# A change to a kernel

A Trainium2 kernel in raw Bass. Each change is traced through the code before it is run; then its result is given, and at the end why.

## The inputs

The reference program's inputs, by name, type and shape:

~~~text
L0_attn_hidden_states: float32 [4, 256, 256]
L0_attn_position_ids: int32 [4, 256]
L0_attn_q_w: float32 [256, 256]
L0_attn_k_w: float32 [256, 256]
L0_attn_v_w: float32 [256, 256]
L0_attn_o_w: float32 [256, 256]
L0_attn_W1: float32 [32, 8, 8]
L0_attn_b1: float32 [32, 1, 8]
L0_attn_ttt_norm_weight: float32 [32, 8]
L0_attn_ttt_norm_bias: float32 [32, 8]
L0_attn_ttt_lr_weight: float32 [32, 1, 256]
L0_attn_ttt_lr_bias: float32 [32, 1]
L0_attn_learnable_token_idx: float32 [16]
L0_attn_post_norm_weight: float32 [256]
L0_attn_post_norm_bias: float32 [256]
L0_ffn_router_gate: float32 [8, 256]
L0_ffn_expert_gate_up: float32 [8, 256, 256]
L0_ffn_expert_down: float32 [8, 128, 256]
~~~

## The kernel

This version passes the check below. Parts that the changes do not touch are left out, as marked.

~~~python
import concourse.bass as bass
from concourse import mybir
from contextlib import ExitStack
F32 = mybir.dt.float32
U32 = mybir.dt.uint32
ALU = mybir.AluOpType
ACT = mybir.ActivationFunctionType
AX = mybir.AxisListType
P = 128
B, L, HS = 4, 256, 256
NH, HD, K = 32, 8, 16
NG = 8
GT = L // NG
KC = HS // P
HH = P // HD
C1 = HD + 1
NE, NI = 8, 128
NF = 2 * B
NS = NF * NE // 2
SLOTS = [0, 3, 5, 5, 5, 5, 5, 4]
SMALL_WIDTHS = dict(ident=P, gam_row=HS, w0=C1 * HD, gam=HD, bet=HD, lrb=1, lti=K, inv=K, bet_row=HS, iota=NE, bmask=4,
                    cmask=4, mask_tok=GT, mask_last=GT, post_w=KC, post_b=KC, sel=P)
SMALL, SMALL_N = {}, 0
# ... lines 24 to 26 left out
EARLY_N = SMALL["bet_row"][0]
EPS, EPS_IN = 1e-6, 1e-5
F32R = mybir.dt.float32r
TOP = 0xFFFFF000
BR = P + 1
RT = NH + NE
def build(nc, x_bt_d, small_d, wkv_d, wq_d, wlrt_d, gup_d, down_d, wo_d, out_d):
    wblk_d = nc.dram_tensor("w_blocks", [B * KC * BR, P], F32, kind="Internal")
    with ExitStack() as ctx:
        def sb(name, shape, dt=F32):
            return ctx.enter_context(nc.sbuf_tensor(name, shape, dt))
        def sem(name):
            return ctx.enter_context(nc.semaphore(name))
        bank = [ctx.enter_context(nc.psum_tensor(f"bank{i}", [P, 512], F32)) for i in range(8)]
# ... lines 41 to 50 left out
        def part(name):
            a, n = SMALL[name]
            return small[:, a:a + n]
        ident, bmask, cmask, mask_tok, mask_last, iota, inv, lti = (
            part(k) for k in ("ident", "bmask", "cmask", "mask_tok", "mask_last", "iota", "inv", "lti"))
# ... lines 56 to 83 left out
        KP = sb("KP", [P, 2, C1, GT])
        KT = sb("KT", [P, 2, GT, C1])
        QP = sb("QP", [P, 2, GT, HD])
# ... lines 87 to 92 left out
        T = sb("T", [P, 5, HD * K])
        S = sb("S", [P, 3, K])
# ... lines 95 to 99 left out
        W = bank[3][:, P:P + HD * C1]
# ... lines 101 to 106 left out
        A = sb("A", [P, 2, 4, KC * B * GT])
# ... lines 108 to 119 left out
        G = sb("G", [P, NF, HS])
        pe_warm = sb("pe_warm", [P, 256])
        warm = sb("warm", [P, 2 * NG + 2])
        xqb = sb("xqb", [P, 2, B, HS])
        zc = x_bt[:, :, :].rearrange("p (u b) c -> p u (b c)", u=2)
        yn = xn[:, :, :].rearrange("p (u b) c -> p u b c", u=2)
        biasr = xn[0:4, :, :].rearrange("p (u b) c -> p u (b c)", u=2)
        x_tok = xkT[:, :, :, :].rearrange("p k j t -> p (k j t)").rearrange("p (f c) -> p f c", c=HS)
        zsq = wkv[:, :, :, :].rearrange("p w k c -> p w (k c)")
        zg = sb("zg", [P, 2, 512])
        zv = sb("zv", [P, 2, 64])
        zs = sb("zs", [P, 2, 64])
        zr = sb("zr", [P, 2, 64])
        o = zg
        ostat = sb("ostat", [P, B, 6])
        omv = sb("omv", [P, B, 2])
# ... lines 136 to 138 left out
        def flat(a):
            return a.rearrange("p a b c -> p (a b c)") if len(a.shape) == 4 else a.rearrange("p a b -> p (a b)")
        sgpad_flat = sgpad[:, :, :, :, :].rearrange("p r h b d -> p (r h b d)")
        gup = (sgpad_flat, flat(G[:, :, :]))
        tops = (flat(x_bt[:, :, :]), flat(A[:, :, :, :]), xn_top[:, :])
        splits = [(gup[0], flat(gup_hi[:, 0]), flat(gup_lo[:, 0])), (gup[1], flat(gup_hi[:, 1]), flat(gup_lo[:, 1])),
                  (flat(xnT[:, :, :, :]), flat(xn_hi[:, :, :, :]), flat(xn_lo[:, :, :, :]))]
        names = """keys0 warm x_0 x_a x_b small small2 wkv wq wlrt gup0 gup1 down wo xt
            dve0 pool0 var std rin xn0 xn xnT xnTc kch kchc qch qchc eta etaT sig wt
            pair0k pair0 pair0T rows rowsc xqb rmax onehot gap s12 wx tok kts
            zero_w zero_d top hi split queries pair pair_done targets sc scored mask masked chain vrc rstd sg w wrow w_saved w_loaded b_saved
            sgT sgp z0 z zc gu gact h hTp hT y g
            zg zv zs zr orow post0 ov os yn yTp yTa yTv o res fin out"""
        S_ = {n: sem("s_" + n) for n in names.split()}
        ROWS = slice(0, P)
        block = ctx.enter_context(nc.Block())
        def f_bank(f):
            return (2, 6, 4, 5, 3, 7, 0, 1)[f]
        @block.sync
        def _(sp):
            sp.dma_start(x_bt[0:P // 2, 0, :], x_bt_d[0:P // 2, 0, :]).then_inc(S_["x_0"], 16)
            sp.dma_start(small[:, 0:EARLY_N], small_d[:, 0:EARLY_N]).then_inc(S_["small"], 16)
            sp.dma_start(x_bt[:, 1:4, :], x_bt_d[:, 1:4, :]).then_inc(S_["x_a"], 16)
            sp.dma_start(x_bt[:, 4:8, :], x_bt_d[:, 4:8, :]).then_inc(S_["x_b"], 16)
            sp.dma_start(wq[:, :, :], wq_d).then_inc(S_["wq"], 16)
            for k in range(KC):
                sp.dma_start(gup[k], gup_d[:, k]).then_inc(S_[f"gup{k}"], 16)
            sp.wait_ge(S_["zero_w"], 1)
            sp.dma_start(bass.AP(wblk_d, 0, [[P, P], [BR * P, B * KC], [1, P]]), wblk[:, 0, :, :]).then_inc(S_["zero_d"], 16)
            sp.dma_start(down[:, :, :], down_d).then_inc(S_["down"], 16)
            sp.dma_start(wo[:, :, :], wo_d).then_inc(S_["wo"], 16)
            sp.wait_ge(S_["zero_d"], 16)
            def save_w(j):
                sp.wait_ge(S_["wrow"], j + 1)
                if j:
                    sp.wait_ge(S_["w_loaded"], 16 * j)
                sp.dma_start(bass.AP(wblk_d, 0, [[HD * P + HD, P], [P, HD], [1, HD]]),
                             wrow[:, 0:HD * HD].rearrange("p (c d) -> p c d", d=HD)).then_inc(S_["w_saved"], 16)
            def load_w(j):
                sp.wait_ge(S_["w_saved"], 16 * (j + 1))
                if j >= 2:
                    sp.wait_ge(S_["z0"], j - 1)
                sp.dma_start(wblk[:, j % 2, :, :],
                             bass.AP(wblk_d, 0, [[P, P], [BR * P, B * KC], [1, P]])).then_inc(S_["w_loaded"], 16)
            def save_b(j):
                if j:
                    sp.wait_ge(S_["b_saved"], 64 * j)
                else:
                    sp.wait_ge(S_["xnT"], 5)
                for b in range(B):
                    sp.dma_start(biasr[j % 4:j % 4 + 1, j // 4, :].rearrange("p (h b d) -> p b h d", b=B, d=HD)[:, b],
                                 wrow[b * NH:b * NH + NH, HD * HD:]).then_inc(S_["b_saved"], 16)
            save_w(0)
            load_w(0)
            save_b(0)
            for j in range(NG):
                if j + 1 < NG:
                    save_w(j + 1)
                if j + 1 < NG:
                    load_w(j + 1)
                if j + 1 < NG:
                    save_b(j + 1)
                if j == 7:
                    sp.wait_ge(S_["sc"], 4 * NG)
                    sp.dma_start(x_tok[:, :, :], x_bt_d).then_inc(S_["xt"], 16)
            for f in range(0, NF, 2):
                sp.wait_ge(S_["fin"], f + 2)
                sp.dma_start(out_d[:, f:f + 2, :], G[:, f:f + 2, :]).then_inc(S_["out"], 16)
            sp.wait_ge(S_["out"], 16 * NF // 2)
        @block.gpsimd
        def _(pool):
            mask_bc = mask[:, :].unsqueeze(1).broadcast_to([P, KC * B, GT])
            def mask_scores(j, i):
                pool.wait_ge(S_["scored"], 4 * j + i)
                scores = A[:, j % 2, i - 1, :].rearrange("p (h t) -> p h t", t=GT)
                pool.tensor_tensor(scores, scores, mask_bc, ALU.mult).then_inc(S_["masked"], 1)
# ... lines 215 to 218 left out
            n = [2]
            def link(ins):
                n[0] += 1
                ins.then_inc(S_["pool0"], 1)
                pool.wait_ge(S_["pool0"], n[0])
            def centre(full, tree, m):
                v = full.rearrange("p (m d) -> p m d", d=HD)
                t4 = tree.rearrange("p (m d) -> p m d", d=4)
                link(pool.tensor_tensor(t4, v[:, :, 0:4], v[:, :, 4:8], ALU.add))
                link(pool.tensor_tensor(t4[:, :, 0:2], t4[:, :, 0:2], t4[:, :, 2:4], ALU.add))
                link(pool.tensor_tensor(t4[:, :, 0:1], t4[:, :, 0:1], t4[:, :, 1:2], ALU.add))
                link(pool.tensor_scalar(t4[:, :, 0:1], t4[:, :, 0:1], -1.0 / HD, 0.0, ALU.mult, ALU.add))
                return pool.tensor_tensor(v, v, t4[:, :, 0:1].broadcast_to([P, m, HD]), ALU.add)
# ... lines 232 to 234 left out
            def normalise_input(first, end, count):
                pool.wait_ge(S_["rin"], count)
                for j in range(first, end):
                    pool.tensor_scalar(xn[:, j, :], x_bt[:, j, :], mv[:, j, 0:1], rstd_in[:, j:j + 1],
                                       ALU.subtract, ALU.mult).then_inc(S_["xn"], 1)
            def bias_targets(j):
                pool.wait_ge(S_["pair_done"] if j else S_["pair0T"], j or 1)
                if j:
                    pool.tensor_copy(KT[:, j % 2, :, 0:HD], KP[:, j % 2, 0:HD, :].rearrange("p c t -> p t c")).then_inc(S_["kts"], 1)
                q = QP[:, j % 2, :, :]
                pool.tensor_tensor(q, q, gb[:, :].unsqueeze(1).broadcast_to([P, GT, HD]), ALU.add).then_inc(S_["targets"], 1)
            def masked_queries(j):
                pool.wait_ge(S_["qchc"], 2 + 2 * (j // 4))
                if j >= 2:
                    pool.wait_ge(S_["sc"], 4 * (j - 1))
                for h in range(4):
                    pool.tensor_scalar(xqm[:, j % 2, :, :, h, :], xqT[:, :, :, GT * j:GT * j + GT],
                                       cmask[:, h:h + 1], 0.0, ALU.mult, ALU.add).then_inc(S_["queries"], 1)
            def hidden_product(i):
                pool.wait_ge(S_["gact"], 3 * (i + 1))
                if i >= 2:
                    pool.wait_ge(S_["hTp"], i - 1)
                pool.tensor_tensor(hh[:, i % 2, :, :], gate[:, i % 2, :, :], upw[:, i % 2, :, :],
                                   ALU.mult).then_inc(S_["h"], 1)
            def half_scale(u):
                for k in range(2):
                    pool.wait_ge(S_["zc"], 4 * u + 4)
                    if u:
                        pool.wait_ge(S_["yn"], 2 * (k + 1))
                    pool.tensor_tensor(zg[:, k, :].rearrange("p (b c) -> p b c", c=HS),
                                       zc[:, u, 512 * k:512 * k + 512].rearrange("p (b c) -> p b c", c=HS),
                                       gam_row.unsqueeze(1).broadcast_to([P, 2, HS]), ALU.mult).then_inc(S_["zg"], 1)
            def pad_grads(j):
                pool.wait_ge(S_["sgT"], j + 1)
                if j >= 2:
                    pool.wait_ge(S_["z"], 2 * (j - 1))
                for hf in range(KC):
                    heads = slice(HH * hf, HH * hf + HH)
                    pool.tensor_tensor(sgpad[:, j % 2, heads, :, :],
                                       sgT[:, :].rearrange("p (h d) -> p h d", d=HD)[:, heads].unsqueeze(2)
                                       .broadcast_to([P, HH, B, HD]),
                                       bmask.unsqueeze(1).unsqueeze(3).broadcast_to([P, HH, B, HD]),
                                       ALU.mult).then_inc(S_["sgp"], 1)
            def residual(f):
                pool.wait_ge(S_["yn"], 2 * B)
                pool.wait_ge(S_["res"], f + 1)
                pool.tensor_tensor(G[:, f, :], G[:, f, :], x_tok[:, f, :], ALU.add).then_inc(S_["fin"], 1)
            def lower_half(n):
                full, hi, lo = splits[n]
                pool.wait_ge(S_["hi"], n + 1)
                pool.tensor_tensor(lo.bitcast(F32R), full, hi, ALU.subtract).then_inc(S_["split"], 1)
            def lower_tiles(first, end):
                pool.wait_ge(S_["hi"], 3)
                pool.tensor_tensor(xn_lo[:, :, first:end, :].bitcast(F32R), xnT[:, :, first:end, :], xn_hi[:, :, first:end, :],
                                   ALU.subtract).then_inc(S_["split"], 1)
            def score_masks():
                pool.wait_ge(S_["tok"], 1)
                link(pool.tensor_scalar(mask2[:, :], mask_last, tok[:, K - 1:K], 0.0, ALU.mult, ALU.add))
                link(pool.tensor_tensor(mask[:, :].rearrange("p (m t) -> p m t", t=K),
                                        mask_tok.rearrange("p (m t) -> p m t", t=K),
                                        tok[:, :].unsqueeze(1).broadcast_to([P, 2, K]), ALU.mult))
                link(pool.tensor_tensor(mask[:, :], mask[:, :], mask2[:, :], ALU.add))
            def routes():
                pool.wait_ge(S_["rmax"], 1)
                pool.tensor_tensor(gap[:, :], mx[:, :, 0], mx[:, :, 1], ALU.subtract).then_inc(S_["gap"], 1)
            def route_weights():
                pool.wait_ge(S_["onehot"], 2)
                pool.wait_ge(S_["s12"], 2)
                for k in range(2):
                    link(pool.tensor_tensor(oh[:, k, :, :], oh[:, k, :, :],
                                            s12[:, k, :].unsqueeze(2).broadcast_to([P, NF, NE]), ALU.mult))
                pool.tensor_tensor(wexp[:, :, :], oh[:, 0, :, :], oh[:, 1, :, :], ALU.add).then_inc(S_["wx"], 1)
            bias_targets(0)
            normalise_input(1, 4, 2)
            normalise_input(4, 8, 3)
            bias_targets(1)
            pool.wait_ge(S_["small2"], 16)
            score_masks()
            lower_half(0)
            lower_half(1)
            masked_queries(0)
            lower_tiles(0, 2)
            routes()
            masked_queries(1)
            route_weights()
            lower_tiles(2, NG)
            for i in range(1, 5):
                mask_scores(0, i)
            def query_bias(n):
                pool.wait_ge(S_["rowsc"], 4)
                for i in range(n, n + 2):
                    rows = xqb[:, i // B, i % B, :]
                    pool.tensor_tensor(rows, rows, bet_row, ALU.add).then_inc(S_["xqb"], 1)
            def first_half_rows():
                for k in range(2):
                    pool.wait_ge(S_["zr"], k + 1)
                    pool.wait_ge(S_["zg"], k + 1)
                    rows = o[:, k, :].rearrange("p (a d) -> p a d", d=HD)
                    link(pool.tensor_tensor(rows, rows, zr[:, k, :].unsqueeze(2).broadcast_to([P, 64, HD]), ALU.mult))
                    pool.wait_ge(S_["xqb"], 2 * B)
                    pool.tensor_tensor(o[:, k, :], o[:, k, :],
                                       xqb[:, 0, 2 * k:2 * k + 2, :].rearrange("p b c -> p (b c)"), ALU.add).then_inc(S_["orow"], 1)
            slot = 0
            for j in range(1, NG):
                slots = list(range(slot, slot + SLOTS[j]))
                slot += SLOTS[j]
                if j == 1:
                    hidden_product(slots.pop(0))
                    pad_grads(0)
                else:
                    pad_grads(j - 1)
                    hidden_product(slots.pop(0))
                mask_scores(j, 1)
                if j > 1:
                    mask_scores(j, 2)
                    hidden_product(slots.pop(0))
                else:
                    hidden_product(slots.pop(0))
                    mask_scores(j, 2)
                mask_scores(j, 3)
                hidden_product(slots.pop(0))
                mask_scores(j, 4)
                if j + 1 < NG:
                    masked_queries(j + 1)
                    bias_targets(j + 1)
                if 1 < j < 6:
                    query_bias(2 * (j - 2))
                if j == 5:
                    half_scale(0)
                for i in slots:
                    hidden_product(i)
                if j == 6:
                    first_half_rows()
            pad_grads(NG - 1)
            half_scale(1)
            pool.wait_ge(S_["xt"], 16)
            for f in range(NF):
                residual(f)
        @block.scalar
        def _(act):
# ... lines 375 to 378 left out
            def input_std(n, first, end):
                act.wait_ge(S_["var"], n + 1)
                if n == 0:
                    act.wait_ge(S_["dve0"], 3)
                act.activation(std_in[:, first:end], mv[:, first:end, 1], ACT.Sqrt,
                               bias=eps_in[:, 0:1]).then_inc(S_["std"], 1)
            def xn_out0():
                act.wait_ge(S_["xnT"], 1)
                act.copy(xnT[:, :, 0, :], bank[4][:, 0:KC * P].rearrange("p (k t) -> p k t", k=KC)).then_inc(S_["xnTc"], 1)
            def xn_out(banks, count, first, end):
                for k in range(KC):
                    act.wait_ge(S_["xnT"], count + k)
                    act.copy(xnT[:, k, first:end, :].rearrange("p j t -> p (j t)"),
                             bank[banks[k]][:, 0:P * (end - first)]).then_inc(S_["xnTc"], 1)
            def keys_out(n, banks, first, end):
                for hf in range(KC):
                    act.wait_ge(S_["kch"], 2 * n + hf + 1)
                    act.copy(xkT[:, hf, first:end, :].rearrange("p j t -> p (j t)"),
                             bank[banks[hf]][:, P * (first % 4):P * (first % 4) + P * (end - first)]).then_inc(S_["kchc"], 1)
            def queries_out(u):
                for hf in range(KC):
                    act.wait_ge(S_["qch"], 2 * u + hf + 1)
                    act.copy(xqT[:, hf, :, P * u:P * u + P].rearrange("p b (j t) -> p j b t", t=GT),
                             bank[hf][:, :].rearrange("p (j b t) -> p j b t", j=4, b=B)).then_inc(S_["qchc"], 1)
            def rates(n, first, end):
                act.wait_ge(S_["etaT"], n + 1)
                if n == 0:
                    act.wait_ge(S_["small"], 16)
                act.activation(sig[:, GT * first:GT * end], eta[:, GT * first:GT * end], ACT.Sigmoid,
                               bias=lrb).then_inc(S_["sig"], 1)
            def query_rows(u):
                for i in range(2 * u, 2 * u + 2):
                    act.wait_ge(S_["rows"], i + 1)
                    act.copy(xqb[:, u, :, P * (i % 2):P * (i % 2) + P],
                             bank[4 + 2 * (i % 2)][:, :].rearrange("p (b c) -> p b c", b=B)).then_inc(S_["rowsc"], 1)
            def high_half(n):
                act.wait_ge(S_["top"], n + 1)
                act.copy(splits[n][1].bitcast(F32R), tops[n]).then_inc(S_["hi"], 1)
            def scores_out(j, i):
                act.wait_ge(S_["sc"], 4 * j + i)
                act.activation(A[:, j % 2, i - 1, :], bank[2][:, 0:256], ACT.Identity,
                               bias=one[:, 0:1]).then_inc(S_["scored"], 1)
            def step_std(n):
                act.wait_ge(S_["vrc"], n + 1)
                act.activation(sv[:, 0, :], sxx[:, :], ACT.Sqrt, bias=eps[:, 0:1], scale=1.0 / HD).then_inc(S_["rstd"], 1)
                act.activation(sv[:, 1, :], sxx[:, :], ACT.Identity, bias=eps[:, 0:1], scale=1.0 / HD).then_inc(S_["rstd"], 1)
            def expert_slot(i):
                f, e = divmod(i, 4)
                if i < NS:
                    bk = bank[4 + i % 2][:, :].rearrange("p (e g i) -> p e g i", e=2, g=2)
                    act.wait_ge(S_["gu"], i + 1)
                    if i >= 2:
                        act.wait_ge(S_["h"], i - 1)
                    act.activation(gate[:, i % 2, :, :], bk[:, :, 0, :], ACT.Silu).then_inc(S_["gact"], 1)
                    for r in range(2):
                        act.activation(upw[:, i % 2, r, :], bk[:, r, 1, :], ACT.Copy,
                                       scale=wexp[:, f, 2 * e + r:2 * e + r + 1]).then_inc(S_["gact"], 1)
                if 1 <= i <= NS:
                    act.wait_ge(S_["hTp"], i)
                    if i >= 3:
                        act.wait_ge(S_["y"], i - 2)
                    act.copy(hT[:, (i - 1) % 2, :, :].rearrange("p e t -> p (e t)"), bank[6][:, 0:2 * P]).then_inc(S_["hT"], 1)
                if i >= 5 and e == 1:
                    act.wait_ge(S_["y"], i - 1)
                    act.activation(G[:, f - 1, :], bank[7][:, 0:HS], ACT.Silu).then_inc(S_["g"], 1)
            def preload_sqrt(n):
                act.activation(warm[:, n:n + 1], eps[:, :], ACT.Sqrt)
            def half_out(u):
                if u:
                    act.wait_ge(S_["zv"], 2)
                views = (zsq.rearrange("p w (k h d) -> p (w k) h d", k=2, d=HD),
                         x_bt[:, 4 * u:4 * u + 4, :].rearrange("p b (h d) -> p b h d", d=HD))
                for view, func in zip(views, (ACT.Square, ACT.Copy)):
                    for k in range(2):
                        if func == ACT.Square:
                            act.wait_ge(S_["z"], 8 * u + 6 + k + 1)
                        act.activation(view[:, :, HH * k:HH * k + HH, :].rearrange("p b h d -> p h b d"),
                                       bank[k][:, :].rearrange("p (h b d) -> p h b d", b=B, d=HD), func
                                       ).then_inc(S_["zc"], 1)
            def norm_z(u):
                for k in range(2):
                    act.wait_ge(S_["zv"], 2 * u + k + 1)
                    act.activation(zs[:, k, :], zv[:, k, :], ACT.Sqrt, bias=eps[:, 0:1], scale=1.0 / HD).then_inc(S_["zs"], 1)
            def norm_o(u):
                for k in range(2):
                    act.wait_ge(S_["ov"], 2 * u + k + 1)
                    act.activation(osd[:, 2 * k:2 * k + 2], omv[:, 2 * k:2 * k + 2, 1], ACT.Sqrt,
                                   bias=eps[:, 0:1]).then_inc(S_["os"], 1)
            def post_rows(f):
                act.wait_ge(S_["yTp"], f + 1)
                for k in range(KC):
                    act.activation(yT[:, f // B, k, :, f % B, :],
                                   bank[f_bank(f)][:, P * k:P * k + P].rearrange("p (j t) -> p j t", t=GT), ACT.Identity,
                                   scale=post_w[:, k:k + 1], bias=post_b[:, k:k + 1]).then_inc(S_["yTa"], 1)
            input_std(0, 0, 1)
            xn_out0()
            rates(0, 0, 1)
            preload_sqrt(0)
            input_std(1, 1, 4)
            step_std(0)
            input_std(2, 4, 8)
            xn_out((2, 4), 2, 1, 4)
# ... lines 481 to 486 left out
            rates(1, 1, NG)
            preload_sqrt(1)
            high_half(2)
            query_rows(0)
# ... lines 491 to 505 left out
            for j in range(1, NG):
# ... lines 507 to 509 left out
                if j == 1:
                    scores_out(1, 1)
                    expert_slot(slots.pop(0))
                    scores_out(1, 2)
                else:
                    preload_sqrt(2 * j)
                    scores_out(j, 1)
                    step_std(2 * j)
                    scores_out(j, 2)
                    if j == 4:
                        half_out(0)
                    if j == 6:
                        norm_z(0)
                    if j == 7:
                        norm_o(0)
# ... lines 525 to 528 left out
                    scores_out(j, 4)
                if j > 1:
                    preload_sqrt(2 * j + 1)
                    step_std(2 * j + 1)
                if j == 4:
                    scores_out(j, 4)
                for i in slots:
                    expert_slot(i)
            act.wait_ge(S_["small2"], 16)
            expert_slot(NS)
            expert_slot(NS + 1)
            preload_sqrt(0)
            half_out(1)
            norm_z(1)
            norm_o(1)
            post_rows(4)
            post_rows(5)
        @block.vector
        def _(v):
            n0 = [0]
            def link(ins, semaphore=S_["dve0"], count=n0):
                count[0] += 1
                ins.then_inc(semaphore, 1)
                v.wait_ge(semaphore, count[0])
            link(v.memset(eps_in[:, :], EPS_IN))
            link(v.memset(eps[:, :], EPS))
            link(v.memset(one[:, :], 1.0))
            def input_stats(sem_name, first, end):
                v.wait_ge(S_[sem_name], 16 if first else 32)
                for j in range(first, end):
                    ins = v.bn_stats(stats[:, j, :], x_bt[:, j, :])
                link(ins)
                for j in range(first, end):
                    ins = v.bn_aggr(mv[:, j, :], stats[:, j, :])
                ins.then_inc(S_["var"], 1)
            def input_rstd(n, first, end):
                v.wait_ge(S_["std"], n + 1)
                v.reciprocal(rstd_in[:, first:end], std_in[:, first:end]).then_inc(S_["rin"], 1)
# ... lines 567 to 586 left out
            def token_rates():
                link(v.tensor_tensor(tok[:, :], inv, lti, ALU.add))
                link(v.tensor_scalar(tok[:, :], tok[:, :], 0.0, None, ALU.max))
                v.tensor_scalar(ntok[:, :], tok[:, K - 1:K], -1.0 / HD, None, ALU.mult).then_inc(S_["tok"], 1)
                v.wait_ge(S_["tok"], 1)
            rows_out = bank[7][:, 0:NG * RT].rearrange("p (j e) -> p j e", e=RT)
            def rates_to_pairs(n, first, end):
                v.wait_ge(S_["eta"], n + 1)
                v.transpose(eta[:, GT * first:GT * end].rearrange("p (j t) -> p j t", t=GT),
                            rows_out[:, first:end, 0:NH]).then_inc(S_["etaT"], 1)
            def keys_by_token(ring, rows):
                return v.transpose(KT[:, ring, :, 0:HD].rearrange("p t c -> p c t"), rows.rearrange("p (h c) -> p c h", c=HD))
            def keys_by_channel(ring, rows):
                return v.transpose(KP[:, ring, 0:HD, :], rows.rearrange("p (h c) -> p c h", c=HD))
            def targets_by_token(ring, rows):
                return v.transpose(QP[:, ring, :, :].rearrange("p t c -> p c t"), rows.rearrange("p (h c) -> p c h", c=HD))
            def group_to_pairs(ring, bk):
                keys_by_channel(ring, bk[:, 0:256])
                return targets_by_token(ring, bk[:, 256:512])
            def route_choices():
# ... lines 607 to 619 left out
                for k in range(2):
                    v.tensor_tensor(oh[:, k, :, :], iota.unsqueeze(1).broadcast_to([P, NF, NE]),
                                    mif[:, :, k:k + 1].broadcast_to([P, NF, NE]), ALU.is_equal).then_inc(S_["onehot"], 1)
            OPS = 17
            def minibatch(j, ring, m, fill, last=False):
# ... lines 625 to 705 left out
            def upper_half(n):
                if n < 2:
                    v.wait_ge(S_[f"gup{n}"], 16)
                else:
                    v.wait_ge(S_["xnTc"], 5)
                if n == 0:
                    v.wait_ge(S_["xn"], 7)
                full = splits[n][0]
                v.tensor_scalar(tops[n].bitcast(U32), full.bitcast(U32), TOP, None, ALU.bitwise_and).then_inc(S_["top"], 1)
            def group(j, ring, fills=lambda m, i: None, last=False):
                def next_pairs(i):
                    if i == 0 and not last:
                        v.wait_ge(S_["pair"], j + 1)
                        first = isinstance(j, int) and j == 1
                        group_to_pairs(1 - ring, bank[5 if first else 2]).then_inc(S_["pair_done"], 1)
                    fills(0, i)
                minibatch(j, ring, 0, next_pairs)
                minibatch(j, ring, 1, lambda i: fills(1, i), last)
                gradients_out(j)
            def gradients_out(j):
                if not isinstance(j, int) or j:
                    v.wait_ge(S_["sgp"], 2 * j)
                v.transpose(sgT[:, :].rearrange("p (h d) -> p d h", d=HD),
                            sgb[:, :, :].rearrange("p d t -> p (d t)")).then_inc(S_["sgT"], 1)
            def half_variance(u):
                for k in range(2):
                    v.wait_ge(S_["zc"], 4 * u + 2)
                    v.tensor_reduce(zv[:, k, :], zsq[:, k, :].rearrange("p (a d) -> p a d", d=HD), AX.X,
                                    ALU.add).then_inc(S_["zv"], 1)
            def first_half_factors():
                for k in range(2):
                    v.wait_ge(S_["zs"], k + 1)
                    v.reciprocal(zr[:, k, :], zs[:, k, :]).then_inc(S_["zr"], 1)
            def row_stats(k):
                for b in range(2):
                    ins = v.bn_stats(ostat[:, 2 * k + b, :], o[:, k, HS * b:HS * b + HS])
                link(ins, S_["post0"], post_count)
                for b in range(2):
                    ins = v.bn_aggr(omv[:, 2 * k + b, :], ostat[:, 2 * k + b, :])
                ins.then_inc(S_["ov"], 1)
            def first_half_stats():
                for k in range(2):
                    v.wait_ge(S_["orow"], k + 1)
                    row_stats(k)
            def second_half_rows(k):
                p0 = post_count
                v.wait_ge(S_["zs"], 3 + k)
                link(v.reciprocal(zr[:, k, :], zs[:, k, :]), S_["post0"], p0)
                v.wait_ge(S_["zg"], 3 + k)
                link(v.tensor_tensor(o[:, k, :].rearrange("p (a d) -> p a d", d=HD),
                                     zg[:, k, :].rearrange("p (a d) -> p a d", d=HD),
                                     zr[:, k, :].unsqueeze(2).broadcast_to([P, 64, HD]), ALU.mult), S_["post0"], p0)
                link(v.tensor_tensor(o[:, k, :], o[:, k, :],
                                     xqb[:, 1, 2 * k:2 * k + 2, :].rearrange("p b c -> p (b c)"), ALU.add), S_["post0"], p0)
                row_stats(k)
            def post_rows(f):
                v.wait_ge(S_["yTp"], f + 1)
                for k in range(KC):
                    v.tensor_scalar(yT[:, f // B, k, :, f % B, :],
                                    bank[f_bank(f)][:, P * k:P * k + P].rearrange("p (j t) -> p j t", t=GT),
                                    post_w[:, k:k + 1], post_b[:, k:k + 1], ALU.mult, ALU.add).then_inc(S_["yTv"], 1)
            def half_normalise(u, k):
                v.wait_ge(S_["os"], 2 * u + k + 1)
                link(v.reciprocal(ors[:, 2 * k:2 * k + 2], osd[:, 2 * k:2 * k + 2]), S_["post0"], post_count)
                for b in range(2):
                    i = 2 * k + b
                    v.tensor_scalar(yn[:, u, i, :], o[:, k, HS * b:HS * b + HS], omv[:, i, 0:1], ors[:, i:i + 1],
                                    ALU.subtract, ALU.mult).then_inc(S_["yn"], 1)
            def gate_rows(first, end):
                for f in range(first, end):
                    v.wait_ge(S_["o"], f + 1)
                    v.wait_ge(S_["g"], f + 1)
                    v.tensor_tensor(G[:, f, :], bank[f_bank(f)][:, 256:512], G[:, f, :], ALU.mult).then_inc(S_["res"], 1)
            post_count = [0]
            def first_fills(i):
# ... lines 781 to 792 left out
            def second_fills(i):
                if i == 0:
                    v.wait_ge(S_["pair"], 1)
                    group_to_pairs(1, bank[6]).then_inc(S_["pair_done"], 1)
                elif i == 1:
                    upper_half(0)
                    upper_half(1)
                    upper_half(2)
                else:
                    rates_to_pairs(1, 1, NG)
# ... lines 803 to 810 left out
            def routes_and_rates(m, i):
                if (m, i) == (0, 1):
                    route_choices()
                    v.wait_ge(S_["sig"], 2)
# ... lines 815 to 818 left out
            def first_half_a(m, i):
                if (m, i) == (0, 1):
                    half_variance(0)
                if (m, i) == (1, 1):
                    first_half_factors()
            def first_half_b(m, i):
                if (m, i) == (0, 1):
                    first_half_stats()
                if (m, i) == (1, 1):
                    half_normalise(0, 0)
                    half_normalise(0, 1)
            group(6, 0, first_half_a)
            group(7, 1, first_half_b, last=True)
            v.wait_ge(S_["small2"], 16)
            for f in range(4):
                post_rows(f)
            half_variance(1)
            gate_rows(0, 2)
            second_half_rows(0)
            second_half_rows(1)
            half_normalise(1, 0)
            half_normalise(1, 1)
            post_rows(6)
            post_rows(7)
            gate_rows(2, NF)
        @block.tensor
        def _(pe):
            pe.wait_ge(S_["warm"], 1)
            for _ in range(7):
                pe.matmul(bank[2][:, 0:256], pe_warm[:, 0:P], pe_warm[:, :], start=True, stop=True)
            pe.wait_ge(S_["small"], 16)
            def xn_channels(banks, first, end):
                for k in range(KC):
                    for j in range(first, end):
                        pe.wait_ge(S_["xn"], j)
                        ins = pe.transpose(bank[banks[k]][:, P * (j - first):P * (j - first) + P], xn[:, j, P * k:P * k + P], ident)
                    ins.then_inc(S_["xnT"], 1)
            def channels(w, banks, u, name, first=0, end=4):
                for hf in range(KC):
                    for k in range(KC):
                        ins = pe.matmul(bank[banks[hf]][:, P * first:P * end], w[:, k, P * hf:P * hf + P],
                                        xnT[:, k, 4 * u + first:4 * u + end, :].rearrange("p j t -> p (j t)"),
                                        start=(k == 0), stop=(k == KC - 1))
                    ins.then_inc(S_[name], 1)
            def rates(first, end):
                for j in range(first, end):
                    for k in range(KC):
                        ins = pe.matmul(bank[7][:, RT * j:RT * j + RT], xnT[:, k, j, :], wlrt[:, k, :],
                                        start=(k == 0), stop=(k == KC - 1))
                ins.then_inc(S_["eta"], 1)
            def pair_rows(j, bk):
                for hf in range(KC):
                    pe.transpose(bk[:, P * hf:P * hf + P], xkT[:, hf, j, :], ident)
                return target_rows(j, bk[:, 256:512])
            def target_rows(j, rows):
                for k in range(KC):
                    ins = pe.matmul(rows, xnT[:, k, j, :], wt[:, k, :], start=(k == 0), stop=(k == KC - 1))
                return ins
            def key_rows(j, rows):
                for k in range(KC):
                    ins = pe.matmul(rows, xnT[:, k, j, :], wk[:, k, :], start=(k == 0), stop=(k == KC - 1))
                return ins
            def tile(j, i):
                bk = bank[2]
                if i == 1 and 1 < j < NG - 1:
                    pe.wait_ge(S_["pair_done"], j + 1)
                elif i == 1 and j == 0:
                    pe.wait_ge(S_["xnTc"], 5)
                else:
                    pe.wait_ge(S_["scored"], 4 * j + max(i - 1, 0))
                if i == 0:
                    pair_rows(j + 1, bk).then_inc(S_["pair"], 1)
                else:
                    q = i - 1
                    pe.wait_ge(S_["queries"], 4 * (j + 1))
                    for hf in range(KC):
                        for b in range(B):
                            ins = pe.matmul(bk[32 * b:32 * b + 32, P * hf:P * hf + P],
                                            xkT[32 * q:32 * q + 32, hf, j, GT * b:GT * b + GT],
                                            xqm[32 * q:32 * q + 32, j % 2, hf, b, :, :].rearrange("p h t -> p (h t)"),
                                            start=True, stop=True)
                    ins.then_inc(S_["sc"], 1)
            def query_rows(u):
                pe.wait_ge(S_["qchc"], 2 * (u + 1))
                if u:
                    pe.wait_ge(S_["rowsc"], 2)
                else:
                    pe.wait_ge(S_["xnTc"], 5)
                    pe.wait_ge(S_["pair_done"], 1)
                for hf in range(KC):
                    for b in range(B):
                        ins = pe.transpose(bank[4 + 2 * hf][:, P * b:P * b + P], xqT[:, hf, b, P * u:P * u + P], ident)
                    ins.then_inc(S_["rows"], 1)
            def expert_slot(i):
                if i < NS:
                    f, e = divmod(i, 4)
                    if i >= 2:
                        pe.wait_ge(S_["gact"], 3 * (i - 1))
                    else:
                        pe.wait_ge(S_["rowsc"], 4)
                        pe.wait_ge(S_["pair_done"], 2)
                        pe.wait_ge(S_["split"], 3)
                        pe.wait_ge(S_["hi"], 3)
                    if i == 8:
                        pe.wait_ge(S_["split"], 4)
                    terms = [(x, w, k) for k in range(KC) for x, w in ((xn_hi, gup_hi), (xn_hi, gup_lo), (xn_lo, gup_hi))]
                    for n, (x, w, k) in enumerate(terms):
                        ins = pe.matmul(bank[4 + i % 2][:, :], x[:, k, f, :].bitcast(F32R),
                                        w[:, k, 2 * e:2 * e + 2, :].rearrange("p e i -> p (e i)").bitcast(F32R),
                                        start=(n == 0), stop=(n == len(terms) - 1))
                    ins.then_inc(S_["gu"], 1)
                if 1 <= i <= NS:
                    pe.wait_ge(S_["h"], i)
                    if i >= 2:
                        pe.wait_ge(S_["hT"], i - 1)
                    for r in range(2):
                        ins = pe.transpose(bank[6][:, P * r:P * r + P], hh[:, (i - 1) % 2, r, :], ident)
                    ins.then_inc(S_["hTp"], 1)
                if i >= 2:
                    f, e = divmod(i - 2, 4)
                    pe.wait_ge(S_["hT"], i - 1)
                    if i == 2:
                        pe.wait_ge(S_["wx"], 1)
                        pe.wait_ge(S_["down"], 16)
                    if e == 0 and f:
                        pe.wait_ge(S_["g"], f)
                    for r in range(2):
                        ins = pe.matmul(bank[7][:, 0:HS], hT[:, i % 2, r, :], down[:, 2 * e + r, :],
                                        start=(e == 0 and r == 0), stop=(e == 3 and r == 1))
                    ins.then_inc(S_["y"], 1)
            def group_start(j):
                pe.wait_ge(S_["w_loaded"], 16 * (j + 1))
                if j == 0:
                    pe.wait_ge(S_["qchc"], 4)
                if j == 4:
                    pe.wait_ge(S_["zc"], 4)
                rows_j = slice(32 * (j % 4), 32 * (j % 4) + 32)
                for hf in range(KC):
                    for b in range(B):
                        ins = pe.matmul(bank[hf][rows_j, :].rearrange("p (h b d) -> p h b d", b=B, d=HD)[:, :, b, :],
                                        xqT[:, hf, b, GT * j:GT * j + GT], wblk[:, j % 2, KC * b + hf, :],
                                        start=(b == 0), stop=False, skip_group_check=True)
                ins.then_inc(S_["z0"], 1)
            def group_end(j):
                pe.wait_ge(S_["masked"], 4 * (j + 1))
                rows_j = slice(32 * (j % 4), 32 * (j % 4) + 32)
                for h in range(NH):
                    hf, r = divmod(h, HH)
                    q, c = r // 4, GT * (4 * hf + r % 4)
                    if r == 0:
                        pe.wait_ge(S_["sgp"], 2 * j + hf + 1)
                    ins = pe.matmul(bank[hf][rows_j, 4 * HD * r:4 * HD * r + 4 * HD], A[:, j % 2, q, c:c + GT],
                                    sgpad[:, j % 2, h, :, :].rearrange("p b d -> p (b d)"),
                                    start=False, stop=(j % 4 == 3 and r == HH - 1), skip_group_check=True)
                    if r == HH - 1:
                        ins.then_inc(S_["z"], 1)
            def half_bias(u):
                pe.wait_ge(S_["small2"], 16)
                pe.wait_ge(S_["b_saved"], 256 * (u + 1))
                for k in range(2):
                    pe.matmul(bank[k][:, :], sel, biasr[:, u, 512 * k:512 * k + 512],
                              start=False, stop=False, skip_group_check=True)
            def post_channels(f):
                pe.wait_ge(S_["yn"], f + 1)
                if f == 4:
                    pe.wait_ge(S_["sgT"], NG)
                if f == 5:
                    pe.wait_ge(S_["g"], NF)
                for k in range(KC):
                    ins = pe.transpose(bank[f_bank(f)][:, P * k:P * k + P], yn[:, f // 4, f % 4, P * k:P * k + P], ident)
                ins.then_inc(S_["yTp"], 1)
            def project(f):
                if f < B:
                    pe.wait_ge(S_["yTv"], 8)
                else:
                    pe.wait_ge(S_["yTa"], 4)
                    pe.wait_ge(S_["yTv"], 12)
                for k in range(KC):
                    ins = pe.matmul(bank[f_bank(f)][:, 256:512], yT[:, f // B, k, f % B].rearrange("p b t -> p (b t)"), wo[:, k, :],
                                    start=(k == 0), stop=(k == KC - 1))
                ins.then_inc(S_["o"], 1)
            pe.wait_ge(S_["xn0"], 1)
            for k in range(KC):
                ins = pe.transpose(bank[4][:, P * k:P * k + P], xn[:, 0, P * k:P * k + P], ident)
            ins.then_inc(S_["xnT"], 1)
            pe.wait_ge(S_["wkv"], 16)
# ... lines 1005 to 1032 left out
                tile(0, i)
            slot = 0
            for j in range(1, NG):
                slots = list(range(slot, slot + SLOTS[j]))
                slot += SLOTS[j]
                expert_slot(slots.pop(0))
                tile(j, 1)
                if j == 1:
                    expert_slot(slots.pop(0))
                if j == 4:
                    half_bias(0)
                group_end(j - 1)
                tile(j, 2)
                if j > 1:
                    expert_slot(slots.pop(0))
                tile(j, 3)
                expert_slot(slots.pop(0))
                tile(j, 4)
                group_start(j)
                if j + 2 < NG:
                    tile(j + 1, 0)
                for i in slots:
                    expert_slot(i)
            half_bias(1)
            expert_slot(NS)
            expert_slot(NS + 1)
            pe.wait_ge(S_["wo"], 16)
            pe.wait_ge(S_["gact"], 3 * NS)
            pe.wait_ge(S_["hT"], NS)
            for f in range(4):
                post_channels(f)
            group_end(NG - 1)
            for f in range(4):
                project(f)
            def zero_products(count):
                for _ in range(count):
                    pe.matmul(bank[1][:, 0:256], pe_warm[:, 0:P], pe_warm[:, :], start=True, stop=True)
            pe.wait_ge(S_["zc"], 8)
            zero_products(8)
            pe.wait_ge(S_["ov"], 3)
            zero_products(10)
            pe.wait_ge(S_["ov"], 4)
            zero_products(5)
            for f in range(4, NF):
                post_channels(f)
            for f in range(4, NF):
                project(f)
def kernel(**inputs):
    import numpy as np
    import concourse.bacc as bacc
    from concourse.bass_utils import run_bass_kernel_spmd
    a = {k: np.ascontiguousarray(w) for k, w in inputs.items()}
    def in_major(w):
        return w.T.reshape(KC, P, -1).transpose(1, 0, 2)
    def rep(w):
        return np.broadcast_to(w.reshape(1, -1), (P, w.size))
    def pairs(w):
        return np.broadcast_to(w.reshape(1, NH, -1), (B, NH, w.size // NH)).reshape(P, -1)
    x = a["L0_attn_hidden_states"]
    gu = a["L0_ffn_expert_gate_up"].reshape(NE, KC, P, NI, 2).transpose(2, 1, 0, 4, 3).reshape(P, KC, NE, 2 * NI)
# ... lines 1093 to 1117 left out
    aps = [nc.dram_tensor(k, w.shape, F32, kind="ExternalInput").ap() for k, w in arrays.items()]
    out = nc.dram_tensor("out", (P, NF, HS), F32, kind="ExternalOutput").ap()
# ... lines 1120 to 1123 left out
~~~

## The check

Each version is built for the chip and then run in the instruction-level simulator with its race detector on. The run must end, and the outputs must be finite and agree with the reference within bounds. A version can fail by a data race, a semaphore race, a deadlock, NaN or inf, wrong values, a read of memory that it has not written, or a refusal by the build. The simulator fills memory that was never written with NaN and refuses most reads of bytes that still belong to an earlier tile.

## Change 1, to the kernel above

~~~diff
--- before.py
+++ after.py
@@ -148,12 +148,16 @@
             pair0k pair0 pair0T rows rowsc xqb rmax onehot gap s12 wx tok kts
             zero_w zero_d top hi split queries pair pair_done targets sc scored mask masked chain vrc rstd sg w wrow w_saved w_loaded b_saved
             sgT sgp z0 z zc gu gact h hTp hT y g
-            zg zv zs zr orow post0 ov os yn yTp yTa yTv o res fin out"""
+            zg zv zs zr orow post0 osum ov os yn yTp yTa yTv o res fin out"""
         S_ = {n: sem("s_" + n) for n in names.split()}
         ROWS = slice(0, P)
         block = ctx.enter_context(nc.Block())
         def f_bank(f):
             return (2, 6, 4, 5, 3, 7, 0, 1)[f]
+        def y_rows(f, k):
+            if f < 4:
+                return bank[2][:, 256 * (f % 2) + P * k:256 * (f % 2) + P * k + P]
+            return bank[f_bank(f)][:, P * k:P * k + P]
         @block.sync
         def _(sp):
             sp.dma_start(x_bt[0:P // 2, 0, :], x_bt_d[0:P // 2, 0, :]).then_inc(S_["x_0"], 16)
@@ -276,7 +280,10 @@
                                        bmask.unsqueeze(1).unsqueeze(3).broadcast_to([P, HH, B, HD]),
                                        ALU.mult).then_inc(S_["sgp"], 1)
             def residual(f):
-                pool.wait_ge(S_["yn"], 2 * B)
+                if f < 2:
+                    pool.wait_ge(S_["osum"], f + 1)
+                else:
+                    pool.wait_ge(S_["yn"], 2 * B)
                 pool.wait_ge(S_["res"], f + 1)
                 pool.tensor_tensor(G[:, f, :], G[:, f, :], x_tok[:, f, :], ALU.add).then_inc(S_["fin"], 1)
             def lower_half(n):
@@ -318,6 +325,7 @@
             masked_queries(1)
             route_weights()
             lower_tiles(2, NG)
+            bias_targets(2)
             for i in range(1, 5):
                 mask_scores(0, i)
             def query_bias(n):
@@ -356,7 +364,8 @@
                 mask_scores(j, 4)
                 if j + 1 < NG:
                     masked_queries(j + 1)
-                    bias_targets(j + 1)
+                    if j > 1:
+                        bias_targets(j + 1)
                 if 1 < j < 6:
                     query_bias(2 * (j - 2))
                 if j == 5:
@@ -468,7 +477,7 @@
                 act.wait_ge(S_["yTp"], f + 1)
                 for k in range(KC):
                     act.activation(yT[:, f // B, k, :, f % B, :],
-                                   bank[f_bank(f)][:, P * k:P * k + P].rearrange("p (j t) -> p j t", t=GT), ACT.Identity,
+                                   y_rows(f, k).rearrange("p (j t) -> p j t", t=GT), ACT.Identity,
                                    scale=post_w[:, k:k + 1], bias=post_b[:, k:k + 1]).then_inc(S_["yTa"], 1)
             input_std(0, 0, 1)
             xn_out0()
@@ -535,11 +544,12 @@
                 for i in slots:
                     expert_slot(i)
             act.wait_ge(S_["small2"], 16)
+            preload_sqrt(0)
+            half_out(1)
             expert_slot(NS)
+            norm_z(1)
             expert_slot(NS + 1)
             preload_sqrt(0)
-            half_out(1)
-            norm_z(1)
             norm_o(1)
             post_rows(4)
             post_rows(5)
@@ -755,14 +765,15 @@
                 link(v.tensor_tensor(o[:, k, :].rearrange("p (a d) -> p a d", d=HD),
                                      zg[:, k, :].rearrange("p (a d) -> p a d", d=HD),
                                      zr[:, k, :].unsqueeze(2).broadcast_to([P, 64, HD]), ALU.mult), S_["post0"], p0)
-                link(v.tensor_tensor(o[:, k, :], o[:, k, :],
-                                     xqb[:, 1, 2 * k:2 * k + 2, :].rearrange("p b c -> p (b c)"), ALU.add), S_["post0"], p0)
+                v.tensor_tensor(o[:, k, :], o[:, k, :],
+                                xqb[:, 1, 2 * k:2 * k + 2, :].rearrange("p b c -> p (b c)"), ALU.add).then_inc(S_["osum"], 1)
+                v.wait_ge(S_["osum"], k + 1)
                 row_stats(k)
             def post_rows(f):
-                v.wait_ge(S_["yTp"], f + 1)
+                v.wait_ge(S_["yTp"], f + 1 if f >= 4 else f // 2 * 2 + 2)
                 for k in range(KC):
                     v.tensor_scalar(yT[:, f // B, k, :, f % B, :],
-                                    bank[f_bank(f)][:, P * k:P * k + P].rearrange("p (j t) -> p j t", t=GT),
+                                    y_rows(f, k).rearrange("p (j t) -> p j t", t=GT),
                                     post_w[:, k:k + 1], post_b[:, k:k + 1], ALU.mult, ALU.add).then_inc(S_["yTv"], 1)
             def half_normalise(u, k):
                 v.wait_ge(S_["os"], 2 * u + k + 1)
@@ -830,17 +841,20 @@
             group(6, 0, first_half_a)
             group(7, 1, first_half_b, last=True)
             v.wait_ge(S_["small2"], 16)
-            for f in range(4):
-                post_rows(f)
+            post_rows(0)
+            post_rows(1)
             half_variance(1)
+            post_rows(2)
+            post_rows(3)
+            second_half_rows(0)
             gate_rows(0, 2)
-            second_half_rows(0)
             second_half_rows(1)
             half_normalise(1, 0)
             half_normalise(1, 1)
+            gate_rows(2, 4)
             post_rows(6)
             post_rows(7)
-            gate_rows(2, NF)
+            gate_rows(4, NF)
         @block.tensor
         def _(pe):
             pe.wait_ge(S_["warm"], 1)
@@ -980,12 +994,16 @@
                               start=False, stop=False, skip_group_check=True)
             def post_channels(f):
                 pe.wait_ge(S_["yn"], f + 1)
+                if f == 0:
+                    pe.wait_ge(S_["scored"], 4 * NG)
+                if f == 2:
+                    pe.wait_ge(S_["yTv"], 4)
                 if f == 4:
                     pe.wait_ge(S_["sgT"], NG)
                 if f == 5:
                     pe.wait_ge(S_["g"], NF)
                 for k in range(KC):
-                    ins = pe.transpose(bank[f_bank(f)][:, P * k:P * k + P], yn[:, f // 4, f % 4, P * k:P * k + P], ident)
+                    ins = pe.transpose(y_rows(f, k), yn[:, f // 4, f % 4, P * k:P * k + P], ident)
                 ins.then_inc(S_["yTp"], 1)
             def project(f):
                 if f < B:
@@ -1039,8 +1057,6 @@
                 tile(j, 1)
                 if j == 1:
                     expert_slot(slots.pop(0))
-                if j == 4:
-                    half_bias(0)
                 group_end(j - 1)
                 tile(j, 2)
                 if j > 1:
@@ -1051,28 +1067,31 @@
                 group_start(j)
                 if j + 2 < NG:
                     tile(j + 1, 0)
+                if j == NG - 1:
+                    post_channels(0)
+                    post_channels(1)
                 for i in slots:
                     expert_slot(i)
-            half_bias(1)
+                if j % 4 == 3:
+                    half_bias(j // 4)
+            group_end(NG - 1)
+            post_channels(2)
+            post_channels(3)
             expert_slot(NS)
             expert_slot(NS + 1)
             pe.wait_ge(S_["wo"], 16)
             pe.wait_ge(S_["gact"], 3 * NS)
             pe.wait_ge(S_["hT"], NS)
             for f in range(4):
-                post_channels(f)
-            group_end(NG - 1)
-            for f in range(4):
                 project(f)
             def zero_products(count):
                 for _ in range(count):
                     pe.matmul(bank[1][:, 0:256], pe_warm[:, 0:P], pe_warm[:, :], start=True, stop=True)
             pe.wait_ge(S_["zc"], 8)
-            zero_products(8)
             pe.wait_ge(S_["ov"], 3)
-            zero_products(10)
+            zero_products(4)
             pe.wait_ge(S_["ov"], 4)
-            zero_products(5)
+            zero_products(1)
             for f in range(4, NF):
                 post_channels(f)
             for f in range(4, NF):
~~~

### Trace

1. Hunks in order.
- Names: new semaphore `osum`; `y_rows` puts tiles 0..3 in bank[2] columns 256*(f%2)+128k, tiles 4..7 as before.
- `residual`: f<2 waits `osum` f+1 instead of `yn` 8; writes `G[:, f]`, reads `x_tok`.
- `bias_targets(2)` moves before `mask_scores(0, i)`; touches `KT`, `KP`, `QP` ring 0, `pair_done`, `kts`, `targets`.
- The loop skips `bias_targets` at j=1.
- ScalarE `post_rows` uses `y_rows` (f=4,5, same addresses).
- ScalarE tail: `half_out(1)`, `expert_slot(32)`, `norm_z(1)`, `expert_slot(33)`; a second `preload_sqrt(0)` writes `warm[:, 0]`.
- VectorE: the add in `second_half_rows` increments `osum`; `post_rows` waits `yTp` 2,2,4,4.
- VectorE tail reordered.
- `post_channels`: waits `scored` 32 (f=0), `yTv` 4 (f=2).
- TensorE: `half_bias` moves after the slots of j=3 and j=7; `post_channels(0,1)` into j=7; `group_end(7)`, `post_channels(2,3)` before the last expert slots; fewer `zero_products`.

2. Can `bias_targets(2)` wait for ever? It needs `pair_done` 2, incremented in `group(1)` after `pair` 2. That `pair_rows` is in omitted TensorE lines 1005 to 1032. VectorE reads it from `bank[5 if first else 2]`, so it precedes TensorE `expert_slot(0)`, which already waits `pair_done` 2 ahead of `group_end(0)`, the printed consumer of `masked` 4. Whether `minibatch` needs `masked` earlier, and whether ring 0 is free, rests on omitted lines. The ring writer is VectorE itself, and the Pool wait is unchanged. No printed cycle.

3. `half_bias(0)` at the end of j=3. It waits `b_saved` 256, so `save_b(3)`, which follows `load_w(3)`; `group_start(3)` already waited `w_loaded` 64. `save_b(3)` waits only `b_saved` 192. No cycle. It follows `group_start(0..3)`, each with `start=True` on its quadrant, so it adds onto set bits. `group_end(3)` at j=4 follows it and `half_out(0)` waits `z` 7 and 8. The Trainium skill, "PSUM — Partial Sum Buffer", states that matmuls start and complete in program order, so `z` covers the bias. `half_bias(1)` precedes `group_end(7)`, covered by `z` 15, 16.

4. `post_channels(0,1)` in j=7: deadlock? They wait `yn` 1, 2 from `half_normalise(0, 0)` at `(m, i) == (1, 1)` of group 7. That needs `os` 1, from `norm_o(0)`, placed after `scores_out(7, 2)` on ScalarE. It needs `rstd` from `step_std(14)`, which precedes the remaining ScalarE slots. With SLOTS[7]=4, slots are 28..31 and only 31 is held behind on TensorE. Pool `hidden_product(31)` waits `gact` 96, then `pad_grads(7)`; neither feeds `yn` 1, 2 in the printed lines. `scored` 32 comes from `scores_out(7, 4)`, whose `sc` 32 is issued earlier and which also closes the overwrite of bank[2] columns 0:256. Columns 256:512 were last read under `pair_done` 7, waited in `tile(6, 1)`. Closed.

5. bank[2] reuse. `post_rows(0,1)` wait `yTp` 2, after both transposes. `post_channels(2)` waits `yTv` 4, all four reads. `post_rows(2,3)` wait `yTp` 4. `project(0)` writes bank[2][:, 256:512] after `yTv` 8. Each hand-over has a wait. `project(1)` into bank 6 follows `hT` 32, and `project(2,3)` into banks 4, 5 follow `gact` 96.

6. Tail for cycles. TensorE: `group_end(7)` needs `sgp` 15, 16 from `pad_grads(7)`, needing `sgT` 8 and `h` 32 issued before; ScalarE slot 31 needs `gu` 32, issued earlier. ScalarE `half_out(1)` needs `z` 16, then `zc` 5..8. TensorE slot 32 needs `h` 32, `hT` 31; ScalarE slot 32 gives `hT` 32 after `hTp` 32. `norm_z(1)` needs `zv` 3, 4 from `half_variance(1)` after `zc` 6. TensorE slot 33 needs `hT` 32 and gives `y` 32; ScalarE slot 33 gives `g` 8. VectorE `second_half_rows(0)` needs `zs` 3, `zg` 3; `half_scale(1)` needs `zc` 8, `yn` 2, 4. `gate_rows(0, 2)` needs `o` 2, so `yTv` 8, issued before. Pool `residual(0)` needs `osum` 1, `res` 1. Every wait is met.

7. `residual` with `osum`. `G[:, f]` is ordered by `res` f+1 and `x_tok` by `xt` 16. `osum` has one incrementer, waited after each increment. Data order holds.

8. The `g` counts. ScalarE slot 33 now follows `norm_z(1)`; waiters are `gate_rows` and `post_channels(5)` on `g` 8, unchanged. `post_channels(4)` writes bank 3, holding `W`, after `sgT` 8. `post_channels(6)` writes bank 0 after `zc` 8.

9. `warm[:, 0]`. There are now two tail writes with no semaphore on either. Between them stand `half_out(1)`, slot 32, `norm_z(1)` and slot 33. Does anything order the first write before the second? The first has no increment of its own. Later ScalarE instructions increment `zc`, and ScalarE waits `zv` 3, which VectorE raises after `zc` 6, so a chain from instructions behind the first write reaches the second. The earlier pair, `preload_sqrt(0)` at the start and at the tail, has the same form of order. This closes only if a later completion on the FIFO covers the earlier write. The Trainium skill calls that queue strict FIFO, and the values written are equal and unread.

10. Moved `half_out(1)`. It writes `zsq` after `zv` 2, and `x_bt[:, 4:8]`, disjoint from `zc[:, 0]`. It reads banks 0, 1 after `z` 15, 16; no TensorE write reaches those banks until `zc` 8. `yn` aliases `xn`, and `biasr` is `xn[0:4]`. `half_normalise(0, k)` writes `yn[:, 0]` after the chain `os`, `ov`, `orow`, `zg`, `zc` 4, `z` 8, beyond `half_bias(0)`. `yn[:, 1]` follows `zc` 8 likewise, beyond `half_bias(1)`.

11. `gate_rows(2, 4)` moved earlier. It reads banks 4, 5 after `o` 3, 4. Tiles 4..7 use banks 3, 7, 0, 1, so TensorE's concurrent writes are elsewhere. `project(4..7)` waits `yTa` 4 and `yTv` 12, reached by `post_rows(6,7)`. `gate_rows(0, 2)` reads bank 2 at `o` 1 while `project(1)` writes bank 6: different banks. `zr` rewritten in `second_half_rows(0)` follows `orow` 2 waited earlier. `o[:, 1]` rewritten by Pool waits `yn` 4.

12. `yT`, written from `post_rows(0)` after `sgT` 8 is issued, has its allocation in omitted lines; its position on VectorE is unchanged, though it no longer follows `hT` 32 through `yTp`. Any alias with expert buffers cannot be seen, and the verdict does not rest on it.

13. Weighing. No printed fault was found. The riskiest new access is the early transpose into bank[2] in j=7, closed by `pe.wait_ge(S_["scored"], 4 * NG)`, and its reuse by `pe.wait_ge(S_["yTv"], 4)`. Remaining doubt is a race through the doubled `warm` write or an unseen alias of `yT`, then a cycle through `bias_targets(2)`. The version is forecast to pass.

Verdict before the run: it passes the check (chance of passing: 62 in 100).

### Result

The version passed the check. It also gave the right result on a Trainium2 chip.

## Why change 1 passed

A near version failed with a data race:

~~~text
PsumBankConflict: PSUM bank conflict (core 0): DVE READ(bank2) and the earlier PE WRITE(bank2) both use PSUM bank 2, partitions 0-31, and nothing orders them: the earlier instruction is PE instruction #957 and engine DVE is only synchronized with PE instructions through #955.
Prior Instruction I-3269 :  PE Matmult out=[dt.float32@bank2_set+384:[[512, 128], [1, 128]]] in=[dt.float32@small_set:[[973, 128], [1, 128]], dt.float32@xn_set+384:[[2048, 128], [1, 128]]] start_tensor_calc=True stop_tensor_calc=True is_transpose=True tile_size=(128, 128) tile_position=(0, 0)  update:S[s_yTp]++1
[cut]
~~~

From that version to this one:

~~~diff
--- before.py
+++ after.py
@@ -771,5 +771,5 @@
                 row_stats(k)
             def post_rows(f):
-                v.wait_ge(S_["yTp"], f + 1)
+                v.wait_ge(S_["yTp"], f + 1 if f >= 4 else f // 2 * 2 + 2)
                 for k in range(KC):
                     v.tensor_scalar(yT[:, f // B, k, :, f % B, :],
~~~

The weakest place is bank[2], where `y_rows` packs two tiles: f=0 in columns 0:256 and f=1 in 256:512. The deciding rule comes from the Trainium skill, "PSUM — Partial Sum Buffer": two engines in one bank and quadrant at once collide even on disjoint columns, so guards go by bank, not address. The message applies the same rule.

The line that holds it is `v.wait_ge(S_["yTp"], f + 1 if f >= 4 else f // 2 * 2 + 2)`. It gives 2, 2, 4, 4 for f=0..3, so VectorE reads only after both tiles of a pair are transposed.

The near version waited `f + 1`. Its prior instruction I-3269 writes `bank2_set+384` from `xn_set+384` and increments `s_yTp`: 256+128, the k=1 transpose of `post_channels(1)`. The message does not name the reader, but the two versions differ only in the waits of f=0 and f=2, and only f=0 reads before `yTp` 2, so the reader is `post_rows(0)`, released at `yTp` 1 (synchronised through #955, two before #957). The same gap at f=2 against `post_channels(3)` is not reported in the message shown.

Before the change `f + 1` sufficed because `f_bank(f)` gave each tile its own bank; tiles 4..7 still have that. From `post_channels(0)` on, the other hand-overs of bank[2] are held by `pair_done` 7, `scored` 32, `yTv` 4, `yTv` 8 and, for the read in `gate_rows`, `o` 1.

The trace in hindsight. The forecast was right. Step 5 decided it ("`post_rows(0,1)` wait `yTp` 2, after both transposes"), without stating the bank rule; step 13 named `scored` and `yTv` as the closing lines and omitted this wait.

Step 2 is false in "The ring writer is VectorE itself": Pool's `bias_targets(2)` also writes `KT[:, 0]` and `QP[:, 0]`.

Steps 2, 4 (`rstd` inside `minibatch`), 9 ("unread") and 12 rested on left-out lines. The run settles that `bias_targets(2)` forms no cycle and that the detector flags neither the doubled `warm[:, 0]` write nor an alias of `yT`.

To carry over. When a change packs several TensorE outputs into column ranges of one PSUM bank, recompute each reader's wait so that it covers every TensorE write that can be in flight to that bank and quadrant, not only the columns read.
